# A change to a kernel

A Trainium2 kernel in Tile for eight cores. Each change is traced through the code before it is run; then its result is given, and at the end why.

## The inputs

From the reference program:

~~~python
kernel_name = 'mk_seq_preln_d1_jaxref_r4_5abbea'
~~~

The reference program's inputs, by name, type and shape, before any split over the cores:

~~~text
L0_attn_x: bfloat16 [4, 2048, 256]
L0_attn_Wq_down: bfloat16 [256, 1024]
L0_attn_Wk_down: bfloat16 [256, 1024]
L0_attn_Wv_down: bfloat16 [256, 1024]
L0_attn_Wq_up_c: bfloat16 [64, 8]
L0_attn_Wq_up_e: bfloat16 [64, 8]
L0_attn_Wk_up_c: bfloat16 [64, 8]
L0_attn_Wk_up_e: bfloat16 [64, 8]
L0_attn_Wv_up: bfloat16 [64, 16]
L0_attn_Wc: bfloat16 [256, 256]
L0_ffn_Wr: bfloat16 [256, 8]
L0_ffn_br: bfloat16 [8]
L0_ffn_W1: bfloat16 [8, 256, 512]
L0_ffn_b1: bfloat16 [8, 512]
L0_ffn_W2: bfloat16 [8, 512, 256]
L0_ffn_b2: bfloat16 [8, 256]
~~~

## The kernel

This version passes the check below.

~~~python
import ml_dtypes
import numpy as np
import concourse.bass as bass
import concourse.tile as tile
from concourse import mybir
from concourse.libnrt import PhysicalAddress, get_dma_mask_from_physical, logical_to_physical_core_id
from concourse.kernels.custom_comms.operand import DstId, remote_transfer
F32 = mybir.dt.float32
FR = mybir.dt.float32r
BF = mybir.dt.bfloat16
U32 = mybir.dt.uint32
ALU = mybir.AluOpType
ACT = mybir.ActivationFunctionType
ET = mybir.EngineType
AX = mybir.AxisListType
T = 2048
C = 256
NCH = 4
PIECES = ((0, 512), (512, 512), (1024, 512), (1536, 256), (1792, 256))
NH = 8
E = 8
SCALE = 0.25
BUDGET = 1200
CAP = 1700
EPS = 1e-5
SHIFT = (25.0, 50.0, 50.0, 50.0)
def input_shard_spec():
    return {
        "L0_attn_x": (("core_a", "core_b"), None, None),
        "L0_attn_Wq_down": (None, "hbm"),
        "L0_attn_Wk_down": (None, "hbm"),
        "L0_attn_Wv_down": (None, "hbm"),
    }
def _consts():
    dim = 8
    inv = 1.0 / 10000.0 ** (np.arange(0, dim, 2, dtype=np.float64) / dim)
    fr = np.arange(T, dtype=np.float64)[:, None] * inv[None, :]
    emb = np.concatenate([fr, fr], -1)
    cos, sin = np.cos(emb).T, np.sin(emb).T
    tab = np.zeros((32, T), np.float32)
    tab[0:8] = 1.0
    tab[8:16] = cos
    tab[16:24:2] = -sin[0::2]
    tab[17:24:2] = sin[1::2]
    tab[24] = 1.0
    tab = np.tile(tab, (4, 1)).astype(np.float32)
    ident = np.eye(128, dtype=np.float32)
    summ = np.zeros((128, 128), np.float32)
    for h in range(4):
        o = 32 * h
        for d in range(8):
            summ[o + d, o + d] = 1
            for a in (8, 16):
                for b in (8, 16):
                    summ[o + a + d, o + b + d] = 1
        summ[o + 24, o + 24] = 1
    even = (np.arange(128) % 2 == 0).astype(np.float32)[:, None]
    iota = np.tile(np.arange(8, dtype=np.float32), (128, 1))
    add = np.zeros((128, 8), np.float32)
    for h in range(4):
        for j in range(NCH):
            add[32 * h + 24, j] = -SHIFT[j] / SCALE
        add[32 * h + 24, 4] = 1.0
    pk = np.concatenate([ident, summ, iota, add, even], 1)
    return tab, np.ascontiguousarray(pk), ident.astype(ml_dtypes.bfloat16)
def kernel(tc, ins, outs):
    nc = tc.nc
    K = Kernel(tc, ins, outs)
    K.emit()
class Kernel:
    def __init__(self, tc, ins, outs):
        self.tc, self.nc, self.ins, self.out = tc, tc.nc, ins, outs[0]
    def emit(self):
        tc = self.tc
        with (
            tc.sbuf_pool(name="const", bufs=1) as self.cp,
            tc.sbuf_pool(name="work", bufs=2) as self.wp,
            tc.sbuf_pool(name="ppool", bufs=4) as self.ptp,
            tc.sbuf_pool(name="hpool", bufs=3) as self.hp,
            tc.psum_pool(name="sps", bufs=5) as self.sps,
            tc.psum_pool(name="pvps", bufs=1) as self.pvps,
            tc.psum_pool(name="misc", bufs=2) as self.mps,
        ):
            cp = self.cp
            self.yr = [cp.tile([128, 2, n // 2], BF, name=f"yr{i}") for i, (_, n) in enumerate(PIECES)]
            self.gat = [cp.tile([128, 8, n], BF, name=f"gat{i}") for i, (_, n) in enumerate(PIECES)]
            shared = [t[:] for t in self.yr + self.gat]
            with tc.collective(replica_groups=[list(range(8))], shared_outs=shared, sems=2 * len(PIECES)) as self.cc:
                with tc.manual_schedule(engines={ET.PE, ET.Activation, ET.DVE}):
                    self.body()
    def loads(self):
        nc, cp, ins = self.nc, self.cp, self.ins
        tab, pk, idb = _consts()
        tabd = nc.inline_tensor(tab)
        pkd = nc.inline_tensor(pk)
        idd = nc.inline_tensor(idb)
        x = ins["L0_attn_x"]
        self.xt = [cp.tile([128, 4, C], BF, name=f"xt{c}") for c in range(NCH)]
        self.pk = cp.tile([128, 273], F32, name="pk")
        self.idb = cp.tile([128, 128], BF, name="idb")
        self.tab, self.wd, self.up = {}, {}, {}
        def ldx(c):
            nc.sync.dma_start(self.xt[c][:], x[0, c * 512:(c + 1) * 512, :].rearrange("(t p) c -> p t c", p=128))
        def ldt(c):
            self.tab[c] = self.wp.tile([128, 512], F32, name="tab")
            nc.sync.dma_start(self.tab[c][:], tabd[:, c * 512:(c + 1) * 512])
        self.ldt = ldt
        def ldw(n, eng):
            t = self.wd[n] = cp.tile([128, 2, 512], BF, name=f"wd{n}")
            eng.dma_start(t[:], ins[f"L0_attn_W{n}_down"].rearrange("(a p) l -> p a l", p=128))
            t = self.up[n] = cp.tile([128, 16], BF, name=f"up{n}")
            parts = ((0, 8, f"L0_attn_W{n}_up_c"), (8, 16, f"L0_attn_W{n}_up_e")) if n != "v" else ((0, 16, "L0_attn_Wv_up"),)
            for lo, hi, name in parts:
                for half in range(2):
                    eng.dma_start(t[64 * half:64 * half + 64, lo:hi], ins[name][:, :])
        nc.scalar.dma_start(self.idb[:], idd[:, :])
        ldx(0)
        ldw("k", nc.scalar)
        ldw("q", nc.sync)
        nc.gpsimd.dma_start(self.pk[:], pkd[:, :])
        ldt(0)
        ldw("v", nc.sync)
        for c in range(1, 4):
            ldx(c)
        self.wc = cp.tile([128, 2, C], BF, name="wc")
        nc.sync.dma_start(self.wc[:], ins["L0_attn_Wc"].rearrange("(a p) c -> p a c", p=128))
        self.wr = cp.tile([128, 2, E], BF, name="wr")
        nc.sync.dma_start(self.wr[:], ins["L0_ffn_Wr"].rearrange("(a p) e -> p a e", p=128))
        self.br_b = cp.tile([128, E], BF, name="br_b")
        nc.sync.dma_start(self.br_b[:], ins["L0_ffn_br"][:].partition_broadcast(128))
        self.b1r = cp.tile([32, 128], BF, name="b1r")
        nc.sync.dma_start(self.b1r[:], ins["L0_ffn_b1"].rearrange("e (b f) -> (e b) f", f=128))
        self.b2 = cp.tile([E, C], BF, name="b2")
        nc.sync.dma_start(self.b2[:], ins["L0_ffn_b2"][:, :])
        self.w1 = [cp.tile([128, 2, 512], BF, name=f"w1_{e}") for e in range(E)]
        self.w2 = [cp.tile([128, 4, C], BF, name=f"w2_{e}") for e in range(E)]
        for e in range(E):
            nc.sync.dma_start(self.w1[e][:], ins["L0_ffn_W1"][e].rearrange("(a p) f -> p a f", p=128))
            nc.sync.dma_start(self.w2[e][:], ins["L0_ffn_W2"][e].rearrange("(b p) c -> p b c", p=128))
        par = nc.sync.partition_id() % 2
        self.xres = []
        for i, (q0, n) in enumerate(PIECES):
            t = cp.tile([128, n // 256, C], BF, name=f"xres{i}")
            v = x[0, q0:q0 + n, :].rearrange("(h t p) c -> p h t c", h=2, p=128)
            nc.sync.dma_start(t[:].unsqueeze(1), v[:, bass.ds(par, 1), :, :])
            self.xres.append(t)
    def warm(self, n):
        if not hasattr(self, "wz"):
            self.wz = self.cp.tile([128, 512], BF, name="wz")
            self.nc.gpsimd.memset(self.wz[:], 0.0)
        for _ in range(n):
            ps = self.mps.tile([128, 512], F32, name="mps")
            self.nc.tensor.matmul(ps[:], self.wz[:, 0:128], self.wz[:], start=True, stop=True)
    def setup(self):
        nc, cp = self.nc, self.cp
        pk = self.pk
        self.v = cp.tile([128, 16, NH, 32], BF, name="v")
        self.iota = pk[:, 256:264]
        self.addv = pk[:, 264:272]
        self.upx = {n: cp.tile([128, 64 if n != "v" else 32], BF, name=f"upx{n}") for n in "kqv"}
        for n in "kqv":
            nc.gpsimd.memset(self.upx[n][:], 0.0)
        self.mhalf = cp.tile([128, 4], F32, name="mhalf")
        nc.gpsimd.memset(self.mhalf[:], -0.5)
        self.base = cp.tile([128, 2], F32, name="base")
        nc.gpsimd.memset(self.base[:], float(np.exp(np.float64(1.0))))
        self.idr = cp.tile([128, 128], FR, name="idr")
        self.summ = cp.tile([128, 128], FR, name="summ")
        self.we = {}
        self.b1t = cp.tile([128, 32], F32, name="b1t")
    def upx_fill(self, n):
        nc, t, u = self.nc, self.upx[n], self.up[n]
        for half in range(2):
            r = slice(64 * half, 64 * half + 64)
            if n == "v":
                nc.vector.tensor_copy(t[r, 16 * half:16 * half + 16], u[r, :])
            else:
                o = 32 * half
                nc.vector.tensor_copy(t[r, o:o + 16], u[r, 0:16])
                nc.vector.tensor_copy(t[r, o + 16:o + 24:2], u[r, 9:16:2])
                nc.vector.tensor_copy(t[r, o + 17:o + 24:2], u[r, 8:16:2])
    def fold_a(self, n):
        nc = self.nc
        wt = self.hp.tile([128, 2, 4, 128], BF, name="h")
        ps = self.sps.tile([128, 2, 4, 128], BF, name="sps")
        for a in range(2):
            for hp in range(4):
                nc.tensor.transpose(ps[:, a, hp, :], self.wd[n][:, a, hp * 128:hp * 128 + 128], self.idb[:])
        nc.scalar.copy(wt[:], ps[:])
        return wt
    def fold_b(self, n, wt):
        nc = self.nc
        w = 64 if n != "v" else 32
        we = self.we[n] = self.cp.tile([128, 2, 4 * w], FR, name=f"we{n}")
        ps2 = self.sps.tile([128, 2, 4, w], F32, name="sps")
        for a in range(2):
            for hp in range(4):
                nc.tensor.matmul(ps2[:, a, hp, :], wt[:, a, hp, :], self.upx[n][:], start=True, stop=True)
        nc.scalar.copy(we[:], ps2[:].rearrange("p a h w -> p a (h w)"))
    def setup_b1(self):
        nc, cp = self.nc, self.cp
        ps = self.mps.tile([128, 32], BF, name="mps")
        nc.tensor.transpose(ps[:], self.b1r[:], self.idb[0:32, 0:32])
        nc.vector.tensor_copy(self.b1t[:], ps[:])
        self.nb1 = cp.tile([128, 32], F32, name="nb1")
        nc.vector.tensor_scalar(self.nb1[:], ps[:], -1.0, None, op0=ALU.mult)
        self.b2m = cp.tile([E, C], FR, name="b2m")
        self.b2e = cp.tile([E, C], FR, name="b2e")
        bm = cp.tile([128, E, 4, E], BF, name="bm")
        nc.gpsimd.memset(bm[:], 0.0)
        for e in range(E):
            nc.gpsimd.tensor_copy(bm[:, e, :, e], self.b1t[:, 4 * e:4 * e + 4])
        yield -4000
        ps = self.mps.tile([E, C], F32, name="mps")
        for e in range(E):
            for f in range(4):
                nc.tensor.matmul(ps[:], bm[:, e, f, :], self.w2[e][:, f, :], start=(e == 0 and f == 0), stop=(e == E - 1 and f == 3))
        nc.vector.tensor_tensor(self.b2e[:], ps[:], self.b2[:], op=ALU.add)
        nc.vector.scalar_tensor_tensor(self.b2m[:], ps[:], self.pk[0:E, 272:273], self.b2[:], op0=ALU.mult, op1=ALU.add)
        yield 4200
    def prep_x1(self, c):
        nc, wp = self.nc, self.wp
        xt = self.xt[c]
        st = wp.tile([128, 4, 6], F32, name="st")
        mv = wp.tile([128, 4, 2], F32, name="mv")
        for t in range(4):
            nc.vector.bn_stats(st[:, t, :], xt[:, t, :])
        for t in range(4):
            nc.vector.bn_aggr(mv[:, t, :], st[:, t, :])
        rs = wp.tile([128, 4], F32, name="rs")
        ve = wp.tile([128, 4], F32, name="ve")
        nc.vector.tensor_scalar(ve[:], mv[:, :, 1], EPS, None, op0=ALU.add)
        nc.gpsimd.tensor_tensor(rs[:], ve[:], self.mhalf[:], op=ALU.pow)
        return mv, rs
    def prep_x2(self, c, mv, rs):
        nc = self.nc
        xn = self.cp.tile([128, 4, C], FR, name="xn")
        for t in range(4):
            nc.vector.tensor_scalar(xn[:, t, :], self.xt[c][:, t, :], mv[:, t, 0:1], rs[:, t:t + 1], op0=ALU.subtract, op1=ALU.mult)
        return xn
    def prep_x3(self, c, xn):
        nc = self.nc
        xT = self.wp.tile([128, 2, 512], FR, name="xT")
        self.xT[c] = xT
        for a in range(2):
            ps = self.mps.tile([128, 512], F32, name="mps")
            for t in range(4):
                nc.tensor.matmul(ps[:, t * 128:t * 128 + 128], xn[:, t, a * 128:a * 128 + 128], self.idr[:], start=True, stop=True)
            if c == 0 and a == 0:
                nc.scalar.copy(xT[:, a, :], ps[:])
            else:
                nc.vector.tensor_copy(xT[:, a, :], ps[:])
            yield 520
    def prep_v(self, c):
        nc = self.nc
        ps = self.mps.tile([128, 4, 128], F32, name="mps")
        for t in range(4):
            for a in range(2):
                nc.tensor.matmul(ps[:, t, :], self.xT[c][:, a, t * 128:t * 128 + 128], self.we["v"][:, a, :], start=(a == 0), stop=(a == 1))
        nc.vector.tensor_copy(self.v[:, c * 4:c * 4 + 4, :, 0:16], ps[:].rearrange("p t (h d) -> p t h d", d=16))
        yield 1000
    def prep_qk(self, c, g):
        nc = self.nc
        self.q[c, g] = self.cp.tile([128, 512], FR, name=f"q{c}_{g}")
        self.k[c, g] = self.cp.tile([128, 512], FR, name=f"k{c}_{g}")
        kp = self.wp.tile([128, 512], FR, name="kp")
        for n, dst, col in (("k", kp, 4), ("q", self.q[c, g], c)):
            ps = self.mps.tile([128, 512], F32, name="mps")
            for a in range(2):
                nc.tensor.matmul(ps[:], self.we[n][:, a, g * 128:g * 128 + 128], self.xT[c][:, a, :], start=(a == 0), stop=(a == 1))
            nc.vector.scalar_tensor_tensor(dst[:], ps[:], self.addv[:, col:col + 1], self.tab[c][:], op0=ALU.add, op1=ALU.mult)
            yield 520
        ps = self.mps.tile([128, 512], F32, name="mps")
        nc.tensor.matmul(ps[:], self.summ[:], kp[:], start=True, stop=True)
        if c == 0 and g == 0:
            nc.scalar.copy(self.k[c, g][:], ps[:])
        else:
            nc.vector.tensor_copy(self.k[c, g][:], ps[:])
        yield 260
    def prep(self, c):
        self.ldt(c)
        mv, rs = self.prep_x1(c)
        yield -3500
        xn = self.prep_x2(c, mv, rs)
        yield -1200
        yield from self.prep_x3(c, xn)
        yield from self.prep_qk(c, 0)
        yield from self.prep_v(c)
        yield from self.prep_qk(c, 1)
    def scores(self, st):
        nc = self.nc
        g, q0, n = st["g"], st["q0"], st["n"]
        q, qo = self.q[q0 // 512, g], q0 % 512
        p = st["p"] = self.ptp.tile([128, 4, 512], BF, name="p")
        tot = sum(w for _, _, w, _ in st["segs"])
        pss = [self.sps.tile([128, 512], F32, name="sps") for _ in range(4)]
        for kb, off, w, col in st["segs"]:
            kc = (kb % 4) * 128
            for h in range(4):
                r = slice(32 * h, 32 * h + 32)
                nc.tensor.matmul(pss[h][:, col:col + w], self.k[kb // 4, g][r, kc:kc + 128], q[r, qo + off:qo + n], start=True, stop=True)
        for h in range(4):
            nc.scalar.activation(p[:, h, 0:tot], pss[h][:, 0:tot], ACT.Exp, scale=SCALE)
            if h % 2 == 1:
                for kb, off, w, col in st["segs"]:
                    if kb * 128 >= q0:
                        v = p[:, h - 1:h + 1, col:col + 128]
                        nc.gpsimd.affine_select(v, v, pattern=[[0, 2], [1, 128]], compare_op=ALU.is_ge, fill=0.0, base=0, channel_multiplier=-1)
    def pvmm(self, st):
        nc = self.nc
        g, n = st["g"], st["n"]
        if st["first"]:
            self.pv = self.pvps.tile([128, 512], F32, name="pv")
        for z, (kb, off, w, col) in enumerate(st["segs"]):
            for h in range(4):
                nc.tensor.matmul(self.pv[32 * h:32 * h + 32, off:n], self.v[:, kb, 4 * g + h, :], st["p"][:, h, col:col + w],
                                 start=st["first"] and z == 0, stop=st["last"] and z == len(st["segs"]) - 1, skip_group_check=True)
    def attn_pv_out(self, i, g):
        n = PIECES[i][1]
        pvs = self.wp.tile([128, 512], FR, name="kp")
        self.nc.vector.tensor_copy(pvs[:, 0:n], self.pv[:, 0:n])
        if g == 0:
            self.y[i] = self.wp.tile([128, 4, 2, 4, 16], BF, name="y")
        return pvs
    def attn_norm(self, i, g, pvs):
        nc = self.nc
        nq = PIECES[i][1] // 128
        ps = self.mps.tile([128, 4, 4, 32], F32, name="mps")
        for qt in range(nq):
            nc.tensor.matmul(ps[:, qt].rearrange("p h d -> p (h d)"), pvs[:, qt * 128:qt * 128 + 128], self.idr[:], start=True, stop=True)
        r = self.rr[:, i, g, 0:nq]
        nc.vector.reciprocal(r, ps[:, 0:nq, :, 16])
        nc.vector.tensor_tensor(self.y[i][:, 0:nq, g, :, :], ps[:, 0:nq, :, 0:16], r.unsqueeze(3).broadcast_to([128, nq, 4, 16]), op=ALU.mult)
        yield 520
    def attn_out(self, i):
        tc, nc = self.tc, self.nc
        n = PIECES[i][1]
        y = self.y[i]
        ps = self.mps.tile([128, 512], BF, name="mps")
        for qt in range(n // 128):
            nc.tensor.transpose(ps[:, qt * 128:qt * 128 + 128], y[:, qt].rearrange("p g h d -> p (g h d)"), self.idb[:])
        yT = self.cp.tile([128, 2, n // 2], BF, name=f"yT{i}")
        nc.vector.tensor_copy(yT[:], ps[:, 0:n].rearrange("p (a b) -> p a b", a=2))
        cc, dst = self.cc, self.yr[i]
        sem = cc.sems[i]
        for arm in tc.SwitchCoreId([ET.Pool], n=128):
            first = arm.logical - arm.logical % 8
            r = arm.logical % 8
            me = arm.pa.phys
            peer = logical_to_physical_core_id(first + (r ^ 1), arm.node_id_4, trn_type="TRN2")
            tr = []
            for to, half, eng in ((me, r % 2, 0x00FF), (peer, 1 - r % 2, 0xFF00)):
                pa = PhysicalAddress.from_phys(to)
                tr.append(remote_transfer(
                    dst_ids=[DstId(rid=pa.rid, pnc=pa.pnc)],
                    dma_engine_mask=get_dma_mask_from_physical(me, to) & eng,
                    remote_sem=sem.sem, src=yT[:, half, :], dst=dst[:, r % 2, :]))
            cc.remote_dma_fused(tr)
        cc.wait_inc(sem, 16, acquire=[dst[:]])
    def post(self, i):
        nc, wp, hp = self.nc, self.wp, self.hp
        q0, nq = PIECES[i]
        tail = i == len(PIECES) - 1
        T2 = nq // 256
        n = nq // 2
        yr = self.yr[i]
        x2 = wp.tile([128, 2, C], F32, name="x2")
        st = wp.tile([128, 2, 6], F32, name="st2")
        mv = wp.tile([128, 2, 2], F32, name="mv2")
        ps = self.mps.tile([128, 2, C], F32, name="mps")
        for t in range(T2):
            for s in range(2):
                nc.tensor.matmul(ps[:, t, :], yr[:, s, t * 128:t * 128 + 128], self.wc[:, s, :], start=(s == 0), stop=(s == 1))
        nc.vector.tensor_tensor(x2[:, 0:T2], ps[:, 0:T2], self.xres[i][:], op=ALU.add)
        for t in range(T2):
            nc.vector.bn_stats(st[:, t, :], x2[:, t, :])
        for t in range(T2):
            nc.vector.bn_aggr(mv[:, t, :], st[:, t, :])
        rs = wp.tile([128, 2], F32, name="rs2")
        ve = wp.tile([128, 2], F32, name="ve2")
        nc.vector.tensor_scalar(ve[:, 0:T2], mv[:, 0:T2, 1], EPS, None, op0=ALU.add)
        nc.gpsimd.tensor_tensor(rs[:, 0:T2], ve[:, 0:T2], self.mhalf[:, 0:T2], op=ALU.pow)
        if tail:
            self.warm(7)
        yield -3000
        xn = wp.tile([128, 2, C], BF, name="xn2")
        for t in range(T2):
            nc.vector.tensor_scalar(xn[:, t, :], x2[:, t, :], mv[:, t, 0:1], rs[:, t:t + 1], op0=ALU.subtract, op1=ALU.mult)
        yield -1000
        ps = self.mps.tile([128, 2, 256], BF, name="mps")
        for a in range(2):
            for t in range(T2):
                nc.tensor.transpose(ps[:, a, t * 128:t * 128 + 128], xn[:, t, a * 128:a * 128 + 128], self.idb[:])
        xT = wp.tile([128, 2, 256], BF, name="xT2")
        nc.vector.tensor_copy(xT[:, :, 0:n], ps[:, :, 0:n])
        yield -1000
        self.push(f"moe{i}", self.moe(i, x2, xT))
    def moe(self, i, x2, xT):
        nc, wp, hp = self.nc, self.wp, self.hp
        q0, nq = PIECES[i]
        tail = i == len(PIECES) - 1
        T2 = nq // 256
        n = nq // 2
        gt = wp.tile([128, 2, E], F32, name="gt")
        gb = wp.tile([128, 2, E], BF, name="gb")
        def router():
            ps = self.mps.tile([128, 2, E], F32, name="mps")
            for t in range(T2):
                for a in range(2):
                    nc.tensor.matmul(ps[:, t, :], xT[:, a, t * 128:t * 128 + 128], self.wr[:, a, :], start=(a == 0), stop=(a == 1))
            yield 60
            lg = wp.tile([128, 2, E], F32, name="lg")
            nc.vector.tensor_tensor(lg[:, 0:T2], ps[:, 0:T2], self.br_b[:].unsqueeze(1).broadcast_to([128, T2, E]), op=ALU.add)
            mx = wp.tile([128, 2, 8], F32, name="mx")
            ix = wp.tile([128, 2, 8], U32, name="ix")
            for t in range(T2):
                nc.vector.max_with_indices(mx[:, t, :], ix[:, t, :], lg[:, t, :])
            fx = wp.tile([128, 2, 2], F32, name="fx")
            nc.vector.tensor_copy(fx[:, 0:T2], ix[:, 0:T2, 0:2])
            d = wp.tile([128, 2], F32, name="d")
            nc.vector.tensor_tensor(d[:, 0:T2], mx[:, 0:T2, 1], mx[:, 0:T2, 0], op=ALU.subtract)
            ee = wp.tile([128, 2], F32, name="ee")
            nc.gpsimd.tensor_tensor(ee[:, 0:T2], self.base[:, 0:T2], d[:, 0:T2], op=ALU.pow)
            yield 0
            wv = wp.tile([128, 2, 2], F32, name="wv")
            nc.vector.tensor_scalar(d[:, 0:T2], ee[:, 0:T2], 1.0, None, op0=ALU.add)
            nc.vector.reciprocal(wv[:, 0:T2, 0], d[:, 0:T2])
            nc.vector.tensor_tensor(wv[:, 0:T2, 1], wv[:, 0:T2, 0], ee[:, 0:T2], op=ALU.mult)
            g1 = wp.tile([128, 2, E], F32, name="g1")
            for t in range(T2):
                nc.vector.tensor_scalar(g1[:, t, :], self.iota, fx[:, t, 0:1], wv[:, t, 0:1], op0=ALU.is_equal, op1=ALU.mult)
                nc.vector.tensor_scalar(gt[:, t, :], self.iota, fx[:, t, 1:2], wv[:, t, 1:2], op0=ALU.is_equal, op1=ALU.mult)
            nc.vector.tensor_tensor(gt[:, 0:T2], gt[:, 0:T2], g1[:, 0:T2], op=ALU.add)
            nc.vector.tensor_copy(gb[:, 0:T2], gt[:, 0:T2])
            yield 0
        acc = x2
        og = self.cp.tile([128, T2, C], BF, name=f"og{i}")
        def bias():
            ps = self.mps.tile([E, 2, 128], BF, name="mps")
            for t in range(T2):
                nc.tensor.transpose(ps[:, t, :], gb[:, t, :], self.idb[:])
            gT = wp.tile([E, 2, 128], FR, name="gT")
            nc.vector.tensor_copy(gT[:, 0:T2], ps[:, 0:T2])
            yield 130
            ps = self.mps.tile([128, 2, C], F32, name="mps")
            for t in range(T2):
                nc.tensor.matmul(ps[:, t, :], gT[:, t, :], (self.b2m if tail else self.b2e)[:], start=True, stop=True)
            nc.vector.tensor_tensor(acc[:, 0:T2], ps[:, 0:T2], x2[:, 0:T2], op=ALU.add)
            yield 260
        F = 512 // n
        def up(e):
            h = hp.tile([128, 4, 256], BF, name="h")
            for f0 in range(0, 4, F):
                ps = self.mps.tile([128, F, n], F32, name="mps")
                for u in range(F):
                    f = f0 + u
                    for a in range(2):
                        nc.tensor.matmul(ps[:, u, :], self.w1[e][:, a, f * 128:f * 128 + 128], xT[:, a, 0:n], start=(a == 0), stop=(a == 1))
                if tail and e % 2 == 1:
                    for u in range(F):
                        f = f0 + u
                        nc.scalar.activation(h[:, f, 0:n], ps[:, u, :], ACT.Relu, bias=self.b1t[:, e * 4 + f:e * 4 + f + 1])
                else:
                    b = self.nb1[:, e * 4 + f0:e * 4 + f0 + F].unsqueeze(2).broadcast_to([128, F, n])
                    nc.vector.tensor_tensor(h[:, f0:f0 + F, 0:n], ps[:], b, op=ALU.max)
                yield 520
            hs[e] = h
        def down(e):
            h = hs.pop(e)
            ps = self.mps.tile([128, 2, C], F32, name="mps")
            for t in range(T2):
                for f in range(4):
                    nc.tensor.matmul(ps[:, t, :], h[:, f, t * 128:t * 128 + 128], self.w2[e][:, f, :], start=(f == 0), stop=(f == 3))
                if t < T2 - 1:
                    yield 520
            dst = og if e == E - 1 else acc
            for t in range(T2):
                nc.vector.scalar_tensor_tensor(dst[:, t, :], ps[:, t, :], gt[:, t, e:e + 1], acc[:, t, :], op0=ALU.mult, op1=ALU.add)
            yield 520
        hs = {}
        rt = router()
        next(rt)
        yield from up(0)
        next(rt)
        yield from up(1)
        next(rt)
        yield from up(2)
        yield from bias()
        yield from down(0)
        for e in range(1, E):
            if 2 < e + 1 < E:
                yield from up(e + 1)
            yield from down(e)
        cc, gat = self.cc, self.gat[i]
        sem = cc.sems[len(PIECES) + i]
        inc = cc.remote_dma_broadcast_einops(gat[:], og[:].rearrange("p t c -> p (t c)"), remote_sem=sem, repeat="R p f -> S p R f")
        cc.wait_inc(sem, inc, acquire=[gat[:]])
        for b in range(4):
            nc.sync.dma_start(self.out[b, q0:q0 + nq, :].rearrange("(r p) c -> p r c", p=128),
                              gat[:, 2 * b:2 * b + 2, :].rearrange("p r (t c) -> p (r t) c", c=C))
        yield 0
    def pull(self, floor, most):
        while self.credit > floor and most > 0:
            for b in self.bg:
                if b["ready"] <= self.now:
                    break
            else:
                return
            try:
                c = next(b["gen"])
                if c < 0:
                    b["ready"] = self.now - c
                else:
                    self.credit -= c
                    most -= c
                    self.now += c
            except StopIteration:
                self.bg.remove(b)
    def drain(self, name):
        for b in list(self.bg):
            if b["name"] == name:
                for _ in b["gen"]:
                    pass
                self.bg.remove(b)
    def push(self, name, gen, front=False, ready=-1):
        b = dict(name=name, gen=gen, ready=ready)
        self.bg.insert(0, b) if front else self.bg.append(b)
    def finish_piece(self, i, pvs):
        yield from self.attn_norm(i, 1, pvs)
        yield -900
        self.attn_out(i)
        yield -3800
        yield from self.post(i)
    def steps(self):
        out = []
        for i, (q0, n) in enumerate(PIECES):
            for g in range(2):
                kbs = list(range((q0 + n) // 128))
                per = 512 // n
                groups = [kbs[z:z + per] for z in range(0, len(kbs), per)]
                for z, ks in enumerate(groups):
                    segs, col = [], 0
                    for kb in ks:
                        off = max(kb * 128 - q0, 0)
                        segs.append((kb, off, n - off, col))
                        col += n - off
                    out.append(dict(i=i, g=g, q0=q0, n=n, segs=segs, tot=col, first=z == 0, last=z == len(groups) - 1))
        return out
    def body(self):
        nc, cp = self.nc, self.cp
        self.xT, self.q, self.k, self.y = {}, {}, {}, {}
        self.rr = cp.tile([128, len(PIECES), 2, 4, 4], F32, name="rr")
        self.loads()
        self.warm(8)
        self.setup()
        wk = self.fold_a("k")
        mv, rs = self.prep_x1(0)
        wq = self.fold_a("q")
        self.upx_fill("k")
        self.upx_fill("q")
        nc.vector.tensor_copy(self.idr[:], self.pk[:, 0:128])
        self.fold_b("k", wk)
        self.fold_b("q", wq)
        xn = self.prep_x2(0, mv, rs)
        nc.vector.tensor_copy(self.summ[:], self.pk[:, 128:256])
        self.upx_fill("v")
        nc.gpsimd.memset(self.v[:, :, :, 16:32], 1.0)
        for _ in self.prep_x3(0, xn):
            pass
        for _ in self.prep_qk(0, 0):
            pass
        wv = self.fold_a("v")
        self.fold_b("v", wv)
        self.credit = 0
        self.now = 0
        self.bg = []
        def rest0():
            yield from self.prep_v(0)
            yield from self.prep_qk(0, 1)
        self.push("p0", rest0())
        steps = self.steps()
        LAG = 2
        for s in range(len(steps) + LAG):
            frac = 1.0
            if s < len(steps):
                st = steps[s]
                if st["first"] and st["g"] == 0:
                    c = st["q0"] // 512
                    self.drain(f"prep{c}")
                    if st["q0"] % 512 == 0 and c < 3:
                        self.push(f"prep{c + 1}", self.prep(c + 1), front=c > 0)
                    if st["i"] == 0:
                        self.push("b1", self.setup_b1())
                if st["first"] and st["g"] == 1 and st["i"] == 0:
                    self.drain("p0")
                self.scores(st)
                t0 = self.now
                self.now += 110 + 260 * st["tot"] / 512
                frac = st["tot"] / 512
            self.credit = min(self.credit + BUDGET * (0.5 + 0.5 * frac), CAP)
            if s == 0:
                self.credit = 1100
            self.pull(800, 300)
            if s >= LAG:
                o = steps[s - LAG]
                self.now += 110 + 260 * o["tot"] / 512
                self.pvmm(o)
                if o["last"]:
                    pvs = self.attn_pv_out(o["i"], o["g"])
                    if o["g"] == 0:
                        self.push(f"norm{o['i']}", self.attn_norm(o["i"], 0, pvs), front=True, ready=self.now + 900)
                    else:
                        self.drain(f"norm{o['i']}")
                        self.drain(f"post{o['i'] - 1}")
                        self.drain(f"moe{o['i'] - 2}")
                        self.push(f"post{o['i']}", self.finish_piece(o["i"], pvs), front=True, ready=self.now + 900)
            self.pull(0, 900)
            self.now = max(self.now + 110, t0 + 4 * (0.84 * steps[min(s, len(steps) - 1)]["tot"] + 50))
        while self.bg:
            self.credit = 1e9
            self.pull(0, 1e9)
            self.now += 100
~~~

## The check

Each version is built for the chip and then run in the instruction-level simulator with its race detector on. The run must end, and the outputs must be finite and agree with the reference within bounds. A version can fail by a data race, a semaphore race, a deadlock, NaN or inf, wrong values, a read of memory that it has not written, or a refusal by the build. The simulator fills memory that was never written with NaN and refuses most reads of bytes that still belong to an earlier tile. Tile gives a tile its slot at its first write; tiles of one tag take their slots in the order in which the code first writes them, while other ready work may be reordered; a deadlock over slots is found when the kernel is built.

## Change 1, to the kernel above

~~~diff
--- before.py
+++ after.py
@@ -67,6 +67,12 @@
     nc = tc.nc
     K = Kernel(tc, ins, outs)
     K.emit()
+class Ring:
+    def __init__(self, pool, n, name):
+        self.pool, self.n, self.name, self.k = pool, n, name, 0
+    def tile(self, shape, dtype, name):
+        self.k = (self.k + 1) % self.n
+        return self.pool.tile(shape, dtype, name=f"{self.name}{self.k}")
 class Kernel:
     def __init__(self, tc, ins, outs):
         self.tc, self.nc, self.ins, self.out = tc, tc.nc, ins, outs[0]
@@ -77,11 +83,13 @@
             tc.sbuf_pool(name="work", bufs=2) as self.wp,
             tc.sbuf_pool(name="ppool", bufs=4) as self.ptp,
             tc.sbuf_pool(name="hpool", bufs=3) as self.hp,
-            tc.psum_pool(name="sps", bufs=5) as self.sps,
+            tc.psum_pool(name="sps", bufs=1) as sps,
             tc.psum_pool(name="pvps", bufs=1) as self.pvps,
-            tc.psum_pool(name="misc", bufs=2) as self.mps,
+            tc.psum_pool(name="misc", bufs=1) as mps,
         ):
             cp = self.cp
+            self.sps = Ring(sps, 5, "sps")
+            self.mps = Ring(mps, 2, "mps")
             self.yr = [cp.tile([128, 2, n // 2], BF, name=f"yr{i}") for i, (_, n) in enumerate(PIECES)]
             self.gat = [cp.tile([128, 8, n], BF, name=f"gat{i}") for i, (_, n) in enumerate(PIECES)]
             shared = [t[:] for t in self.yr + self.gat]
~~~

### Trace

1. Hunks in order.
 - Hunk 1 adds class `Ring`: its `tile` advances `self.k` modulo `n` and requests name `sps0..4` or `mps0..1`.
 - Hunk 2 sets pools `sps` and `misc` to `bufs=1` and binds them to locals; `pvps` keeps its one slot.
 - Hunk 3 builds `self.sps = Ring(sps, 5, "sps")` and `self.mps = Ring(mps, 2, "mps")`. Shapes, semaphores and instructions are unchanged.

2. Space and names. The const pool has `bufs=1` and holds `xt0..xt3` alive together, so `name=` separates tiles into tags. The tags are then five of sps, one `pv` and two of mps, one slot each. The largest tiles are 2 KiB per partition: `[128, 512]` F32, `[128, 2, 4, 128]` BF, and `[128, F, n]` F32 with F·n = 512. That makes 5+1+2 = 8 banks, which is what the Trainium skill's PSUM page gives per partition. Every call passes `name=`, as `Ring.tile` requires. Space closes.

3. What the ring changes. Before, a tile of tag `mps` took whichever of two slots was free. Now call number j gets tag `mps{j mod 2}`, and call j+2 must wait until the tile of call j has had its last reader. The question is whether any tile stays open while two later tiles of its ring are written.

4. The sps ring. `fold_a` takes one tile and reads it with `nc.scalar.copy(wt[:], ps[:])`; `fold_b` does likewise. `scores` takes four at once, writes them, and reads each by `nc.scalar.activation(p[:, h, 0:tot], ...)` before it returns. The first calls, `fold_a("k")`, `fold_a("q")`, `fold_b("k")`, `fold_b("q")`, get 1, 2, 3, 4; `fold_a("v")` gets 0, `fold_b("v")` 1, and the first scores get 2, 3, 4, 0. The next four get 1, 2, 3, 4, whose earlier readers are all issued already. At most four are open at once, from consecutive calls, so they never share a tag. This ring costs at most some waiting.

5. The mps ring, early users. `warm(8)` takes tags 1,0,...,1,0, with no readers. `prep_x3` writes `ps`, copies it and only then yields; `prep_qk`, `prep_v` and `attn_norm` also issue the reader before the yield. `setup_b1` reads its first `ps` through `nb1` before `yield -4000`. In `post`, `x2` reads `ps` before `warm(7)`. None stays open across a yield.

6. The mps ring in `moe`. `router` takes `ps`, writes its logits by matmul, then reaches `yield 60`. Its reader, `nc.vector.tensor_tensor(lg[:, 0:T2], ps[:, 0:T2], ...)`, is issued only at the second `next(rt)`. Between them stands `yield from up(0)`. So the router tile is open for the whole of `up(0)`.

7. Piece 0 by hand: nq = 512, T2 = 2, n = 256, F = 512 // 256 = 2. `range(0, 4, 2)` gives f0 = 0 and 2, so `up(0)` takes two tiles. Let the router tile have tag `mps{k}`. With no other generator between, f0 = 0 takes the other tag and f0 = 2 takes `mps{k}` again. If a foreground generator takes a tile at the yield inside `up`, that one meets `mps{k}` instead, and the collision is earlier. Two or more calls always fall in the gap.

8. Is there a cycle? The matmul of f0 = 2 needs the slot, hence the completed `lg` read on DVE. `body` runs under `manual_schedule(engines={ET.PE, ET.Activation, ET.DVE})`, so DVE is taken to keep the written order. There the `nc.vector.tensor_tensor(h[:, f0:f0 + F, 0:n], ps[:], b, op=ALU.max)` of f0 = 2 precedes `lg`, because e = 0 never takes the scalar branch. That max waits for the matmul, the matmul for the slot, the slot for `lg`, and `lg` for the max. The cycle closes. Formerly the f0 = 2 tile could reuse the slot freed by f0 = 0.

9. Remaining places. Pieces 1 and 2 repeat step 7. For pieces 3 and 4, n = 128 and F = 4, so `up(0)` takes one tile and does not collide by itself. `down` with T2 = 2 also holds `ps` over `yield 520`; a front-pushed generator taking two tiles there would add another cycle, depending on credit.

10. Weighing. No access loses its ordering and every operand stays legal, so races and stale reads do not come first. The router tile of piece 0 is a cycle independent of interleaving. The remaining doubt is whether the manual schedule truly holds DVE order, since its definition is not printed. The forecast is a slot deadlock, found at build.

Verdict before the run: it deadlocks (chance of passing: 4 in 100).

### Result

The version deadlocked.

~~~text
concourse.bass_interp.DeadlockException: Deadlock detected!
Tile mps1_1128 (needed by I-1129, InstMatmult from kernel.py::466) is waiting for a slot of tag 'mps1' (without tag= or offset=, a tile's tag is its name) of pool 'misc' (bufs=1); all of that tag's slots are held by mps1_1109.
If the tiles on a line above must be live at the same time, raise bufs= for their tag or give some of them another tag.
Core 0, ins I-1130, InstMatmult from kernel.py::466 deadlocked waiting for instruction I-1129, InstMatmult from kernel.py::466 to start in instruction I-1130
Core 0, ins I-1131, InstMatmult from kernel.py::466 deadlocked waiting for instruction I-1130, InstMatmult from kernel.py::466 to start in instruction I-1131
Core 0, ins I-1133, InstTensorTensor from kernel.py::473 deadlocked waiting for instruction I-1130, InstMatmult from kernel.py::466 to complete in instruction I-1133
Core 0, ins I-1133, InstTensorTensor from kernel.py::473 deadlocked waiting for instruction I-1132, InstMatmult from kernel.py::466 to complete in instruction I-1133
Core 0, ins I-1135, InstTensorTensor from kernel.py::421 deadlocked waiting for instruction I-1133, InstTensorTensor from kernel.py::473 to start in instruction I-1135
Core 0, ins I-1138, InstMax from kernel.py::425 deadlocked waiting for instruction I-1135, InstTensorTensor from kernel.py::421 to complete in instruction I-1138
Core 0, ins I-1139, InstMaxIndex from kernel.py::425 deadlocked waiting for instruction I-1135, InstTensorTensor from kernel.py::421 to complete in instruction I-1139
Core 0, ins I-1139, InstMaxIndex from kernel.py::425 deadlocked waiting for instruction I
~~~

## Trying a fix

Steps 6 to 8 found this: mps1_1128 is the second tile of `up(0)`, mps1_1109 likely the router's; max I-1133 precedes `lg` I-1135 on DVE. Every ring tile needs its readers issued before a yield, so `down` (step 9) is mended as well.

~~~diff
--- before.py
+++ after.py
@@ -417,7 +417,7 @@
                 for a in range(2):
                     nc.tensor.matmul(ps[:, t, :], xT[:, a, t * 128:t * 128 + 128], self.wr[:, a, :], start=(a == 0), stop=(a == 1))
-            yield 60
             lg = wp.tile([128, 2, E], F32, name="lg")
             nc.vector.tensor_tensor(lg[:, 0:T2], ps[:, 0:T2], self.br_b[:].unsqueeze(1).broadcast_to([128, T2, E]), op=ALU.add)
+            yield 60
             mx = wp.tile([128, 2, 8], F32, name="mx")
             ix = wp.tile([128, 2, 8], U32, name="ix")
@@ -476,14 +476,11 @@
         def down(e):
             h = hs.pop(e)
-            ps = self.mps.tile([128, 2, C], F32, name="mps")
-            for t in range(T2):
-                for f in range(4):
-                    nc.tensor.matmul(ps[:, t, :], h[:, f, t * 128:t * 128 + 128], self.w2[e][:, f, :], start=(f == 0), stop=(f == 3))
-                if t < T2 - 1:
-                    yield 520
             dst = og if e == E - 1 else acc
             for t in range(T2):
-                nc.vector.scalar_tensor_tensor(dst[:, t, :], ps[:, t, :], gt[:, t, e:e + 1], acc[:, t, :], op0=ALU.mult, op1=ALU.add)
-            yield 520
+                ps = self.mps.tile([128, C], F32, name="mps")
+                for f in range(4):
+                    nc.tensor.matmul(ps[:], h[:, f, t * 128:t * 128 + 128], self.w2[e][:, f, :], start=(f == 0), stop=(f == 3))
+                nc.vector.scalar_tensor_tensor(dst[:, t, :], ps[:], gt[:, t, e:e + 1], acc[:, t, :], op0=ALU.mult, op1=ALU.add)
+                yield 520
         hs = {}
         rt = router()
~~~

Every `mps` tile now has its readers issued before its generator yields, so a reused tag waits only for earlier work. The yielded amounts stay the same, so the interleaving of generators is unchanged. The `[128, C]` tiles fit in their banks, leaving eight in use. Each half of `down` still uses the same `gt` and `acc` columns. A remaining risk is another slot cycle in the `work` pool, but the kernel before the change had the same order there. Chance of passing: 93 in 100.

The patched version passed the check.

The run confirms that the two edits together pass; neither was tested alone, and the patched version was not run on a chip. The patch cures the fault and keeps both rings. It gives up placing `up(0)` between the router's matmuls and `lg` on DVE. "Every ring tile needs its readers issued before a yield" is too strong: a tile may stay open while only one further `mps` tile is requested. Nor is the order in the `work` pool wholly that of the kernel before the change: `lg` is now written before `up(0)` and before whatever other generators write at the yields of `up(0)`. No printed `mps` use still needs mending.

## Why change 1 failed

The deciding rule is in the code: `Ring` names tags in turn, each with `bufs=1`, so call j+2 must have call j's slot even when the other slot is free. In the passing kernel one tag with two slots protected these lines: the f0 = 2 tile could take the slot that f0 = 0 had freed, while the router tile kept its own.

On a chip. The build stops while the instructions are being ordered, so no program exists and nothing reaches a chip.

The trace in hindsight. The forecast was right, and by the real cause. Steps 6 to 8 decided it and hold. Step 1 lists three hunks where the diff has two (the second also builds the rings), which changes nothing.

Step 8 rested on a guess, that `manual_schedule` keeps DVE order. The message bears it out here: the `lg` instruction waits for the earlier max to start. Step 9's second opening, `down` holding its tile over `yield 520`, was not run to failure; the patched version closes it by giving each half its own tile.

To carry over. When a shared pool of n slots becomes n one-slot tags taken in turn, check each tile held across a yield or a call: n further requests before its reader is issued bring its tag round again, and they close a cycle if that reader, by the written order of an engine, must wait for work that needs the new tile.
